# A change to a kernel

A Trainium2 kernel in raw Bass. Each change is traced through the code before it is run; then its result is given, and at the end why.

## The inputs

From the reference program:

~~~python
kernel_name = 'mk_adaln_ffn_d1_seqx_r8_59cd53'
~~~

The reference program's inputs, by name, type and shape:

~~~text
x: float32 [8, 128, 512]
itok_B_0_23: int32 [8]
L0_cond_W: float32 [512, 512]
L0_cond_b: float32 [512]
L0_cond_lora_As: float32 [32, 512, 16]
L0_cond_lora_Bs: float32 [32, 16, 512]
L0_ffn_W_base: float32 [512, 512]
L0_ffn_b_base: float32 [512]
L0_ffn_W_router: float32 [8, 512]
L0_ffn_A: float32 [8, 16, 512]
L0_ffn_B: float32 [8, 512, 16]
~~~

## The kernel

This version passes the check below.

~~~python
from contextlib import ExitStack
import concourse.bass as bass
from concourse import mybir
F32 = mybir.dt.float32
F32R = mybir.dt.float32r
BF16 = mybir.dt.bfloat16
I32 = mybir.dt.int32
U32 = mybir.dt.uint32
ALU = mybir.AluOpType
ACT = mybir.ActivationFunctionType
P = 128
D = 512
KB = D // P
NB = 8
R = 16
NE = 8
SLOTS = 32
IDLE = 28
SCALING = 2.0
WC = D + NE + NE * R
PAIRS = NB // 2
PT = 2 * P
AHEAD = 4
CH = D + WC
CB = CH + 4
NT = NE + NE * R
QB = 280
QA = D - QB
WA = NT + QA
COLS = [slice(0, QB), slice(QB, WC)]
W0_PIECES = [slice(D - P, D + QB), slice(D + QB, CB), slice(0, D - P)]
HSTEP = P + R
LROW, HROW, CROW = 2 * R, 4 * R, 6 * R
GK = CROW + 2
AW = R + WA + R
T0 = 512 - P
PARTS = [(b, s) for b in range(NB - 2) for s in range(2)] + [(NB - 2, 1), (NB - 1, 1), (NB - 2, 0), (NB - 1, 0)]
def nth(b, s):
    return PARTS.index((b, s)) + 1
def build(nc, x, xn_in, w, tbl, idx, bbase, bt, out):
    with ExitStack() as ctx:
        def sb(name, shape, dt=F32):
            return ctx.enter_context(nc.sbuf_tensor(name, shape, dt))
        def sem(name):
            return ctx.enter_context(nc.semaphore(name))
        wt = sb("wt", [P, KB, CB])
        xt = sb("xt", [P, PAIRS, KB, PT])
        xn = sb("xn", [P, NB, D])
        ab = sb("ab", [P, NB, 2, KB, R])
        btt = sb("btt", [P, D])
        idx_sb = sb("idx_sb", [1, NB], I32)
        wt_hi = sb("wt_hi", [P, KB, CH], F32R)
        wt_lo = sb("wt_lo", [P, KB, CH], F32R)
        x_hi = sb("x_hi", [P, PAIRS, KB, PT], F32R)
        x_lo = sb("x_lo", [P, PAIRS, KB, PT], F32R)
        as_hl = sb("as_hl", [P, NB, KB, 2, R], F32R)
        bs_hi = sb("bs_hi", [P, KB, NB, R], F32R)
        bs_lo = sb("bs_lo", [P, KB, NB, R], F32R)
        bt_hi = sb("bt_hi", [P, D], F32R)
        bt_lo = sb("bt_lo", [P, D], F32R)
        am = sb("am", [P, KB, 2, AW], F32R)
        bm = sb("bm", [P, KB, 2, QB], F32R)
        g_hl = sb("g_hl", [P, 2, WC], F32R)
        g_st = sb("g_st", [P, PAIRS, WC], F32R)
        bsum = sb("bsum", [P, WC])
        bsum_hl = sb("bsum_hl", [P, 2, WC], F32R)
        h_stack = sb("h_stack", [P, PAIRS, 2 * HSTEP])
        h_t = sb("h_t", [P, PAIRS, 2, P], F32R)
        top = sb("top", [P, PAIRS, 2, 8])
        top_at = sb("top_at", [P, PAIRS, 2, 8], U32)
        onehot = sb("onehot", [P, PAIRS, 2, 2, NE])
        diff = sb("diff", [P, PAIRS, 2, 2])
        wk = sb("wk", [P, PAIRS, 2, 2])
        whot = sb("whot", [P, PAIRS, 2, 2, NE])
        we = sb("we", [P, PAIRS, 2, NE])
        hw = sb("hw", [P, PAIRS, 2, P])
        hw_hi = sb("hw_hi", [P, NB, P], F32R)
        hw_lo = sb("hw_lo", [P, NB, P], F32R)
        ident = sb("ident", [P, P])
        ones = sb("ones", [P, P])
        ones_r = sb("ones_r", [P, P], F32R)
        iota = sb("iota", [P, NE])
        ps = ctx.enter_context(nc.psum_tensor("ps", [P, 8, 512], F32))
        G_BANK, C_BANK = 0, 2
        def first_bank(p):
            return 0 if p % 2 else 4
        def a_bank(b):
            return ps[:, first_bank(b // 2) + b % 2, :]
        def b_bank(b):
            return ps[:, first_bank(b // 2) + 2 + b % 2, :]
        def rt_at(b):
            return 0 if b % 2 else R
        def a_scratch(p):
            n = first_bank(p)
            return ps[:, n:n + 2, T0:]
        def b_scratch(p):
            n = first_bank(p) + 2
            return ps[:, n:n + 2, T0:]
        def across(p, even, odd, width):
            at = first_bank(p) * 512 + even
            step = 512 + odd - even
            flat = ps[:].rearrange("p b c -> p (b c)")
            return flat[:, at:at + 2 * step].rearrange("p (t c) -> p t c", t=2)[:, :, 0:width]
        w0_in = [sem(f"w0_in{n}") for n in range(len(W0_PIECES))]
        w_in = [sem(f"w_in{k}") for k in range(KB)]
        idx_in = sem("idx_in")
        ab_in = sem("ab_in")
        x_in = [sem(f"x_in{p}") for p in range(PAIRS)]
        xn_in_done = [sem(f"xn_in{p}") for p in range(PAIRS)]
        bt_in = sem("bt_in")
        bbase_in = sem("bbase_in")
        bsum_zero = sem("bsum_zero")
        const = sem("const")
        id_zero = sem("id_zero")
        ones_rounded = sem("ones_rounded")
        w0_hi_done = sem("w0_hi_done")
        w_hi_done = sem("w_hi_done")
        wc_hi_done = sem("wc_hi_done")
        w_lo_done = sem("w_lo_done")
        wc_lo_done = sem("wc_lo_done")
        ab_hi_done = sem("ab_hi_done")
        bs_lo_done = sem("bs_lo_done")
        as_lo_done = sem("as_lo_done")
        bt_hi_done = sem("bt_hi_done")
        bt_lo_done = sem("bt_lo_done")
        x_hi_done = sem("x_hi_done")
        x_lo_done = sem("x_lo_done")
        m_done = sem("m_done")
        m_hi_done = sem("m_hi_done")
        m_lo_done = sem("m_lo_done")
        bsum_done = sem("bsum_done")
        bsum_hi_done = sem("bsum_hi_done")
        bsum_lo_done = sem("bsum_lo_done")
        g_done = sem("g_done")
        g_hi_done = sem("g_hi_done")
        g_lo_done = sem("g_lo_done")
        c_done = sem("c_done")
        c_hi_done = sem("c_hi_done")
        c_lo_done = sem("c_lo_done")
        gst_in = [sem(f"gst_in{p}") for p in range(PAIRS)]
        cst_in = sem("cst_in")
        as_put = sem("as_put")
        a_done = sem("a_done")
        stack_done = sem("stack_done")
        ht_ps = sem("ht_ps")
        ht_done = sem("ht_done")
        ht_lo_done = sem("ht_lo_done")
        slot_done = sem("slot_done")
        diff_done = sem("diff_done")
        share_done = sem("share_done")
        hw_done = sem("hw_done")
        hwt_ps = sem("hwt_ps")
        hw_hi_done = sem("hw_hi_done")
        hw_lo_done = sem("hw_lo_done")
        dve_step = sem("dve_step")
        f_done = sem("f_done")
        out_ready = sem("out_ready")
        out_written = sem("out_written")
        block = ctx.enter_context(nc.Block())
        @block.sync
        def _(sp):
            for n in (0, 2):
                sp.dma_start(wt[:, 0, W0_PIECES[n]], w[:, 0, W0_PIECES[n]]).then_inc(w0_in[n], 16)
            for k in range(1, KB - 1):
                sp.dma_start(wt[:, k, :], w[:, k, :]).then_inc(w_in[k], 16)
            sp.dma_start(wt[:, KB - 1, :], w[:, KB - 1, :]).then_inc(w_in[KB - 1], 16)
            sp.dma_start(xt[:, 0], x[:, 0]).then_inc(x_in[0], 16)
            sp.wait_ge(idx_in, 16)
            for b in range(NB):
                slot = sp.value_load(idx_sb[0:1, b:b + 1], min_val=0, max_val=SLOTS - 1)
                sp.dma_start(ab[:, b].rearrange("p c k r -> p (c k r)"),
                             tbl[bass.ds(slot, 1)].rearrange("s p n -> (s p) n")).then_inc(ab_in, 16)
            sp.dma_start(xt[:, 1], x[:, 1]).then_inc(x_in[1], 16)
            sp.dma_start(btt[:], bt).then_inc(bt_in, 16)
            for p in range(2, PAIRS):
                sp.dma_start(xt[:, p], x[:, p]).then_inc(x_in[p], 16)
            for p in range(PAIRS):
                rows = slice(2 * R * p, 2 * R * (p + 1))
                if p == 0:
                    sp.wait_ge(g_hi_done, 2)
                sp.dma_start(g_st[0:LROW, p, :].bitcast(F32),
                             g_hl[rows, 0, :].bitcast(F32)).then_inc(gst_in[p], 16)
                sp.dma_start(g_st[HROW:CROW, p, :].bitcast(F32),
                             g_hl[rows, 0, :].bitcast(F32)).then_inc(gst_in[p], 16)
                if p == 0:
                    sp.wait_ge(g_lo_done, 2)
                sp.dma_start(g_st[LROW:HROW, p, :].bitcast(F32),
                             g_hl[rows, 1, :].bitcast(F32)).then_inc(gst_in[p], 16)
                if p == 0:
                    sp.wait_ge(c_hi_done, 2)
                    sp.wait_ge(c_lo_done, 2)
                    for i in range(2):
                        sp.dma_start(g_st[CROW + i:CROW + i + 1, :, :].bitcast(F32),
                                     bsum_hl[0:1, i:i + 1, :].bitcast(F32).to_broadcast([1, PAIRS, WC])
                                     ).then_inc(cst_in, 16)
            for p in range(PAIRS):
                sp.dma_start(xn[:, 2 * p:2 * p + 2, :],
                             xn_in[2 * p:2 * p + 2].rearrange("b p c -> p b c")).then_inc(xn_in_done[p], 16)
            for b in range(NB - 2):
                sp.wait_ge(out_ready, nth(b, 1))
                sp.dma_start(out[b], xn[:, b, :]).then_inc(out_written, 16)
            sp.wait_ge(out_ready, nth(NB - 1, 1))
            sp.dma_start(out[NB - 1, :, QB:D], xn[:, NB - 1, QB:D]).then_inc(out_written, 16)
            sp.wait_ge(out_ready, nth(NB - 2, 0))
            sp.dma_start(out[NB - 2], xn[:, NB - 2, :]).then_inc(out_written, 16)
            sp.wait_ge(out_ready, nth(NB - 1, 0))
            sp.dma_start(out[NB - 1, :, 0:QB], xn[:, NB - 1, 0:QB]).then_inc(out_written, 16)
            sp.wait_ge(out_written, 16 * (NB + 1))
        @block.gpsimd
        def _(pool):
            nc.gpsimd.memset(bsum[:], 0.0).then_inc(bsum_zero, 1)
            nc.gpsimd.memset(ident[:], 0.0).then_inc(id_zero, 1)
            nc.gpsimd.memset(ones[:], 1.0).then_inc(const, 1)
            nc.gpsimd.memset(h_stack[:], 0.0).then_inc(id_zero, 1)
            pool.wait_ge(id_zero, 2)
            nc.gpsimd.affine_select(out=ident[:], in_=ident[:], compare_op=ALU.not_equal, fill=1.0, base=0,
                                    pattern=[[-1, P]], channel_multiplier=1).then_inc(const, 1)
            for t in range(2):
                nc.gpsimd.memset(h_stack[:, :, t * P + CROW:t * P + GK], 1.0 / SCALING).then_inc(const, 1)
            nc.gpsimd.iota(iota[:], pattern=[[1, NE]], base=0, channel_multiplier=0,
                           allow_small_or_imprecise_dtypes=True).then_inc(const, 1)
            pool.wait_ge(const, 1)
            nc.gpsimd.tensor_copy(ones_r[:], ones[:]).then_inc(ones_rounded, 1)
            def x_split(p, n):
                pool.wait_ge(x_hi_done, 2 * p + n + 1)
                k = slice(2 * n, 2 * n + 2)
                nc.gpsimd.tensor_tensor(x_lo[:, p, k, :], xt[:, p, k, :], x_hi[:, p, k, :].bitcast(F32),
                                        ALU.subtract).then_inc(x_lo_done, 1)
            def put_adapter(b):
                if b >= 2:
                    pool.wait_ge(a_done, b - 1)
                at = AW - R if b % 2 else 0
                nc.gpsimd.tensor_copy(am[:, :, :, at:at + R], as_hl[:, b].bitcast(F32)).then_inc(as_put, 1)
            pool.wait_ge(bs_lo_done, 1)
            pool.wait_ge(ab_hi_done, 2)
            nc.gpsimd.tensor_tensor(as_hl[:, :, :, 1, :], ab[:, :, 0], as_hl[:, :, :, 0, :].bitcast(F32),
                                    ALU.subtract).then_inc(as_lo_done, 1)
            pool.wait_ge(as_lo_done, 1)
            put_adapter(0)
            put_adapter(1)
            for p in range(2):
                for n in range(2):
                    x_split(p, n)
            put_adapter(2)
            x_split(2, 0)
            put_adapter(3)
            x_split(2, 1)
            put_adapter(4)
            x_split(3, 0)
            put_adapter(5)
            x_split(3, 1)
            put_adapter(6)
            put_adapter(7)
        @block.scalar
        def _(act):
            def hi(dst, src):
                return nc.scalar.activation(dst, src, ACT.Copy)
            act.dma_start(idx_sb[:], idx).then_inc(idx_in, 16)
            act.dma_start(wt[:, 0, W0_PIECES[1]], w[:, 0, W0_PIECES[1]]).then_inc(w0_in[1], 16)
            act.wait_ge(bsum_zero, 1)
            act.dma_start(bsum[0:1, :], bbase).then_inc(bbase_in, 16)
            act.wait_ge(w0_in[0], 16)
            hi(wt_hi[:, 0, D:D + QB], wt[:, 0, D:D + QB]).then_inc(wc_hi_done, 1)
            act.wait_ge(w0_in[1], 16)
            hi(wt_hi[:, 0, D + QB:CH], wt[:, 0, D + QB:CH]).then_inc(wc_hi_done, 1)
            def w_high(k):
                act.wait_ge(w_in[k], 16)
                hi(wt_hi[:, k, D:CH], wt[:, k, D:CH]).then_inc(wc_hi_done, 1)
                hi(wt_hi[:, k, 0:D], wt[:, k, 0:D]).then_inc(w_hi_done, 1)
            def x_high(p):
                act.wait_ge(x_in[p], 16)
                for k in range(0, KB, 2):
                    hi(x_hi[:, p, k:k + 2, :], xt[:, p, k:k + 2, :]).then_inc(x_hi_done, 1)
            w_high(1)
            w_high(2)
            w_high(3)
            x_high(0)
            act.wait_ge(ab_in, 16 * NB)
            hi(bs_hi[:].rearrange("p k b r -> p b k r"), ab[:, :, 1]).then_inc(ab_hi_done, 1)
            hi(as_hl[:, :, :, 0, :], ab[:, :, 0]).then_inc(ab_hi_done, 1)
            act.wait_ge(bsum_done, KB)
            hi(bsum_hl[:, 0], bsum[:]).then_inc(bsum_hi_done, 1)
            for i in range(KB):
                act.wait_ge(m_done, i + 1)
                hi(bm[:, i, 0, :], ps[:, 2 * i, 0:QB]).then_inc(m_hi_done, 1)
                hi(am[:, i, 0, R:R + WA], ps[:, 2 * i + 1, 0:WA]).then_inc(m_hi_done, 1)
            x_high(1)
            act.wait_ge(bt_in, 16)
            nc.scalar.activation(bt_hi[:], btt[:], ACT.Copy, scale=SCALING).then_inc(bt_hi_done, 1)
            act.wait_ge(g_done, 1)
            for s, c in enumerate(COLS):
                hi(g_hl[:, 0, c], ps[:, G_BANK + s, 0:c.stop - c.start]).then_inc(g_hi_done, 1)
            act.wait_ge(c_done, 1)
            for s, c in enumerate(COLS):
                hi(bsum_hl[0:1, 0, c], ps[0:1, C_BANK + s, 0:c.stop - c.start]).then_inc(c_hi_done, 1)
            x_high(2)
            x_high(3)
            def stack_t(p):
                act.wait_ge(ht_ps, p + 1)
                nc.scalar.activation(h_t[0:GK, p], b_scratch(p)[0:GK], ACT.Copy,
                                     scale=SCALING).then_inc(ht_done, 1)
            def shares(p):
                act.wait_ge(diff_done, p + 1)
                nc.scalar.activation(wk[:, p], diff[:, p], ACT.Sigmoid).then_inc(share_done, 1)
            def weighted_hi(p):
                act.wait_ge(hwt_ps, p + 1)
                hi(hw_hi[:, 2 * p:2 * p + 2, :], a_scratch(p)).then_inc(hw_hi_done, 1)
            for p in range(PAIRS):
                stack_t(p)
                shares(p)
                weighted_hi(p)
        @block.vector
        def _(dve):
            steps = [0]
            def link(ins):
                steps[0] += 1
                ins.then_inc(dve_step, 1)
                dve.wait_ge(dve_step, steps[0])
            def lo(dst, src, high):
                return nc.vector.tensor_tensor(dst, src, high.bitcast(F32), ALU.subtract)
            for n, c in ((0, slice(D - P, D)), (2, slice(0, D - P))):
                dve.wait_ge(w0_in[n], 16)
                nc.vector.tensor_copy(wt_hi[:, 0, c], wt[:, 0, c]).then_inc(w0_hi_done, 1)
            def bias_sum(k):
                if k > 0:
                    dve.wait_ge(bsum_done, k)
                nc.vector.scalar_tensor_tensor(out=bsum[:], in0=wt[:, k, D:CH], scalar=wt[:, k, CH:CH + 1],
                                               in1=bsum[:], op0=ALU.mult, op1=ALU.add).then_inc(bsum_done, 1)
            for s, c in enumerate(COLS):
                dve.wait_ge(wc_hi_done, s + 1)
                c = slice(D + c.start, D + c.stop)
                lo(wt_lo[:, 0, c], wt[:, 0, c], wt_hi[:, 0, c]).then_inc(wc_lo_done, 1)
            dve.wait_ge(w0_hi_done, 2)
            lo(wt_lo[:, 0, 0:D], wt[:, 0, 0:D], wt_hi[:, 0, 0:D]).then_inc(w_lo_done, 1)
            for k in range(1, KB):
                dve.wait_ge(wc_hi_done, k + 2)
                lo(wt_lo[:, k, D:CH], wt[:, k, D:CH], wt_hi[:, k, D:CH]).then_inc(wc_lo_done, 1)
                dve.wait_ge(w_hi_done, k)
                lo(wt_lo[:, k, 0:D], wt[:, k, 0:D], wt_hi[:, k, 0:D]).then_inc(w_lo_done, 1)
                if k == 1:
                    dve.wait_ge(bbase_in, 16)
                bias_sum(k - 1)
            bias_sum(KB - 1)
            dve.wait_ge(ab_hi_done, 1)
            lo(bs_lo[:].rearrange("p k b r -> p b k r"), ab[:, :, 1],
               bs_hi[:].rearrange("p k b r -> p b k r")).then_inc(bs_lo_done, 1)
            for i in range(KB):
                if i == 2:
                    dve.wait_ge(bsum_hi_done, 1)
                    lo(bsum_hl[:, 1], bsum[:], bsum_hl[:, 0]).then_inc(bsum_lo_done, 1)
                dve.wait_ge(m_hi_done, 2 * i + 1)
                lo(bm[:, i, 1, :], ps[:, 2 * i, 0:QB], bm[:, i, 0, :]).then_inc(m_lo_done, 1)
                dve.wait_ge(m_hi_done, 2 * i + 2)
                lo(am[:, i, 1, R:R + WA], ps[:, 2 * i + 1, 0:WA], am[:, i, 0, R:R + WA]).then_inc(m_lo_done, 1)
            for s, c in enumerate(COLS):
                dve.wait_ge(g_hi_done, s + 1)
                lo(g_hl[:, 1, c], ps[:, G_BANK + s, 0:c.stop - c.start], g_hl[:, 0, c]).then_inc(g_lo_done, 1)
            for s, c in enumerate(COLS):
                dve.wait_ge(c_hi_done, s + 1)
                lo(bsum_hl[0:1, 1, c], ps[0:1, C_BANK + s, 0:c.stop - c.start],
                   bsum_hl[0:1, 0, c]).then_inc(c_lo_done, 1)
            dve.wait_ge(bt_hi_done, 1)
            nc.vector.scalar_tensor_tensor(out=bt_lo[:], in0=btt[:], scalar=SCALING, in1=bt_hi[:].bitcast(F32),
                                           op0=ALU.mult, op1=ALU.subtract).then_inc(bt_lo_done, 1)
            def stack(p):
                copies = h_stack[:, p].rearrange("p (t c) -> p t c", t=2)[:, :, 0:CROW]
                dve.wait_ge(a_done, 2 * p + 2)
                if p == 0:
                    dve.wait_ge(const, 5)
                nc.vector.tensor_copy(
                    copies.rearrange("p t (l c) -> p t l c", l=3)[:, :, :, 0:R],
                    across(p, 0, WA, R)[:, :, None, :].to_broadcast([P, 2, 3, R])).then_inc(stack_done, 1)
            def split(p):
                rows = slice(HROW, CROW)
                dve.wait_ge(ht_done, p + 1)
                nc.vector.scalar_tensor_tensor(
                    out=h_t[rows, p], in0=b_scratch(p)[rows], scalar=SCALING,
                    in1=h_t[rows, p].bitcast(F32), op0=ALU.mult, op1=ALU.subtract).then_inc(ht_lo_done, 1)
            def choose(p):
                logits = [a_bank(2 * p + t)[:, rt_at(t):rt_at(t) + NE] for t in range(2)]
                dve.wait_ge(slot_done, p + 1)
                for t in range(2):
                    link(nc.vector.max(top[:, p, t, :], logits[t]))
                nc.vector.tensor_tensor(diff[:, p], top[:, p, :, 0:2], top[:, p, :, 1::-1],
                                        ALU.subtract).then_inc(diff_done, 1)
                for t in range(2):
                    link(nc.vector.max_index(top_at[:, p, t, :], top[:, p, t, :], logits[t]))
                link(nc.vector.tensor_tensor(
                    onehot[:, p], iota[:, None, None, :].to_broadcast([P, 2, 2, NE]),
                    top_at[:, p, :, 0:2, None].to_broadcast([P, 2, 2, NE]), ALU.is_equal))
            def weigh(p):
                dve.wait_ge(share_done, p + 1)
                link(nc.vector.tensor_tensor(whot[:, p], onehot[:, p],
                                             wk[:, p, :, :, None].to_broadcast([P, 2, 2, NE]), ALU.mult))
                link(nc.vector.tensor_tensor(we[:, p], whot[:, p, :, 0, :], whot[:, p, :, 1, :], ALU.add))
                nc.vector.tensor_tensor(
                    hw[:, p].rearrange("p t (e r) -> p t e r", e=NE),
                    across(p, R + NE, NE, P).rearrange("p t (e r) -> p t e r", e=NE),
                    we[:, p, :, :, None].to_broadcast([P, 2, NE, R]), ALU.mult).then_inc(hw_done, 1)
            def weighted_lo(p):
                dve.wait_ge(hw_hi_done, p + 1)
                lo(hw_lo[:, 2 * p:2 * p + 2, :], a_scratch(p), hw_hi[:, 2 * p:2 * p + 2, :]).then_inc(hw_lo_done, 1)
            def finish(b, s):
                if nth(b, s) % 4 == 1:
                    dve.wait_ge(xn_in_done[b // 2], 16)
                at = rt_at(b) + NT
                c, src = ((slice(0, QB), b_bank(b)[:, 0:QB]), (slice(QB, D), a_bank(b)[:, at:at + QA]))[s]
                dve.wait_ge(f_done, nth(b, s))
                nc.vector.tensor_tensor(xn[:, b, c], src, xn[:, b, c], ALU.add).then_inc(out_ready, 1)
            def finish_block(b):
                finish(b, 0)
                finish(b, 1)
            stack(0)
            split(0)
            choose(0)
            weigh(0)
            stack(1)
            weighted_lo(0)
            split(1)
            choose(1)
            finish_block(0)
            weigh(1)
            finish_block(1)
            weighted_lo(1)
            stack(2)
            finish_block(2)
            split(2)
            finish_block(3)
            choose(2)
            weigh(2)
            stack(3)
            weighted_lo(2)
            split(3)
            choose(3)
            weigh(3)
            finish_block(4)
            weighted_lo(3)
            finish_block(5)
            finish(6, 1)
            finish(7, 1)
            finish(6, 0)
            finish(7, 0)
        @block.tensor
        def _(pe):
            mm = nc.tensor.matmul
            one = nc.const_aps.tensor(1.0, [P, P], BF16)
            for _ in range(IDLE):
                mm(ps[:, 7, 0:P], one, one, start=True, stop=True)
            def m_part(k, i, s, a, c, first=False, last=False):
                cols = COLS[s]
                return mm(ps[:, 2 * i + s, 0:cols.stop - cols.start], a[:, k, i * P:(i + 1) * P],
                          c[:, k, D + cols.start:D + cols.stop], start=first, stop=last)
            for k in range(KB - 1):
                if k == 0:
                    for s in range(2):
                        pe.wait_ge(wc_hi_done, s + 1)
                        for n, group in enumerate(((3,), (0, 1, 2))):
                            pe.wait_ge(w0_hi_done, n + 1)
                            for i in group:
                                m_part(k, i, s, wt_hi, wt_hi, first=True)
                else:
                    pe.wait_ge(w_hi_done, k)
                    pe.wait_ge(wc_hi_done, k + 2)
                    for s in range(2):
                        for i in range(KB):
                            m_part(k, i, s, wt_hi, wt_hi)
                pe.wait_ge(wc_lo_done, k + 2)
                for s in range(2):
                    for i in range(KB):
                        m_part(k, i, s, wt_hi, wt_lo)
                pe.wait_ge(w_lo_done, k + 1)
                for s in range(2):
                    for i in range(KB):
                        m_part(k, i, s, wt_lo, wt_hi)
            k = KB - 1
            pe.wait_ge(w_hi_done, KB - 1)
            pe.wait_ge(wc_hi_done, KB + 1)
            pe.wait_ge(wc_lo_done, KB + 1)
            pe.wait_ge(w_lo_done, KB)
            for i in range(KB):
                for s in range(2):
                    m_part(k, i, s, wt_hi, wt_hi)
                    m_part(k, i, s, wt_hi, wt_lo)
                    last = m_part(k, i, s, wt_lo, wt_hi, last=True)
                last.then_inc(m_done, 1)
            pe.wait_ge(ab_hi_done, 1)
            pe.wait_ge(bs_lo_done, 1)
            pe.wait_ge(m_lo_done, 2)
            for s, c in enumerate(COLS):
                for k in range(KB):
                    for n, (a, v) in enumerate(((bs_hi, wt_hi), (bs_hi, wt_lo), (bs_lo, wt_hi))):
                        last = mm(ps[:, G_BANK + s, 0:c.stop - c.start], a[:, k].rearrange("p b r -> p (b r)"),
                                  v[:, k, D + c.start:D + c.stop],
                                  start=(k == 0 and n == 0), stop=(k == KB - 1 and n == 2))
            last.then_inc(g_done, 1)
            pe.wait_ge(ones_rounded, 1)
            pe.wait_ge(bsum_hi_done, 1)
            pe.wait_ge(bsum_lo_done, 1)
            pe.wait_ge(m_lo_done, 4)
            for s, c in enumerate(COLS):
                for i in range(2):
                    last = mm(ps[:, C_BANK + s, 0:c.stop - c.start], ones_r[:], bsum_hl[:, i, c],
                              start=(i == 0), stop=(i == 1))
            last.then_inc(c_done, 1)
            def routed(b, rows=range(KB)):
                if b == 0:
                    pe.wait_ge(m_lo_done, 2 * KB)
                if b == 2:
                    pe.wait_ge(g_lo_done, 2)
                if rows[0] == 0:
                    if b % 2 == 0:
                        pe.wait_ge(x_hi_done, b + 2)
                        pe.wait_ge(x_lo_done, b + 2)
                    if b >= AHEAD:
                        pe.wait_ge(out_ready, nth(b - AHEAD, 1))
                    pe.wait_ge(as_put, b + 1)
                at = R if b % 2 else 0
                p, tok = b // 2, slice((b % 2) * P, (b % 2 + 1) * P)
                for i in rows:
                    for n, (v, level) in enumerate(((x_hi, 0), (x_hi, 1), (x_lo, 0))):
                        last = mm(a_bank(b)[:, 0:R + WA], v[:, p, i, tok], am[:, i, level, at:at + R + WA],
                                  start=(i == 0 and n == 0), stop=False, skip_group_check=True)
                if rows[-1] == KB - 1:
                    last.then_inc(a_done, 1)
            def plain(b):
                pe.wait_ge(ht_lo_done, b // 2 + 1)
                p, tok = b // 2, slice((b % 2) * P, (b % 2 + 1) * P)
                for i in range(KB):
                    for n, (v, level) in enumerate(((x_hi, 0), (x_hi, 1), (x_lo, 0))):
                        mm(b_bank(b)[:, 0:QB], v[:, p, i, tok], bm[:, i, level, :],
                           start=(i == 0 and n == 0), stop=False, skip_group_check=True)
            def stack_transpose(p):
                if p == 0:
                    pe.wait_ge(const, 2)
                if p == 1:
                    pe.wait_ge(c_lo_done, 2)
                pe.wait_ge(stack_done, p + 1)
                for t in range(2):
                    last = mm(b_bank(2 * p + t)[0:GK, T0:], h_stack[:, p, t * P:t * P + GK], ident[:],
                              is_transpose=True, start=True, stop=True, skip_group_check=True)
                last.then_inc(ht_ps, 1)
            def slots_routed(p):
                if p == 0:
                    pe.wait_ge(cst_in, 32)
                pe.wait_ge(ht_lo_done, p + 1)
                pe.wait_ge(gst_in[p], 48)
                for t in range(2):
                    at = rt_at(t)
                    last = mm(a_bank(2 * p + t)[:, at:at + WA], h_t[0:GK, p, t, :], g_st[0:GK, p, QB:WC],
                              start=False, stop=False, skip_group_check=True)
                last.then_inc(slot_done, 1)
            def slots_plain(b):
                mm(b_bank(b)[:, 0:QB], h_t[0:GK, b // 2, b % 2, :], g_st[0:GK, b // 2, 0:QB],
                   start=False, stop=False, skip_group_check=True)
            def weighted_transpose(p):
                pe.wait_ge(hw_done, p + 1)
                for t in range(2):
                    last = mm(a_bank(2 * p + t)[:, T0:], hw[:, p, t, :], ident[:],
                              is_transpose=True, start=False, stop=False, skip_group_check=True)
                last.then_inc(hwt_ps, 1)
            def experts(b, s):
                if b == 0 and s == 0:
                    pe.wait_ge(bt_hi_done, 1)
                    pe.wait_ge(bt_lo_done, 1)
                pe.wait_ge(hw_lo_done, b // 2 + 1)
                at = rt_at(b) + NT
                dst, c = ((b_bank(b)[:, 0:QB], slice(0, QB)), (a_bank(b)[:, at:at + QA], slice(QB, D)))[s]
                for n, (v, m) in enumerate(((hw_hi, bt_hi), (hw_hi, bt_lo), (hw_lo, bt_hi))):
                    last = mm(dst, v[:, b, :], m[:, c], start=False, stop=(n == 2), skip_group_check=True)
                last.then_inc(f_done, 1)
            def experts_block(b):
                experts(b, 0)
                experts(b, 1)
            routed(0)
            routed(1)
            routed(2, range(0, 2))
            stack_transpose(0)
            routed(2, range(2, KB))
            slots_routed(0)
            routed(3)
            plain(0)
            weighted_transpose(0)
            stack_transpose(1)
            plain(1)
            slots_plain(0)
            slots_plain(1)
            slots_routed(1)
            experts_block(0)
            experts_block(1)
            plain(2)
            plain(3)
            slots_plain(2)
            slots_plain(3)
            routed(4)
            weighted_transpose(1)
            routed(5)
            experts_block(2)
            stack_transpose(2)
            experts_block(3)
            routed(6, range(0, 2))
            slots_routed(2)
            routed(6, range(2, KB))
            routed(7)
            weighted_transpose(2)
            stack_transpose(3)
            plain(4)
            slots_routed(3)
            plain(5)
            slots_plain(4)
            slots_plain(5)
            experts_block(4)
            experts_block(5)
            weighted_transpose(3)
            plain(6)
            experts(6, 1)
            experts(7, 1)
            slots_plain(6)
            experts(6, 0)
            plain(7)
            slots_plain(7)
            experts(7, 0)
def kernel(**inputs):
    import numpy as np
    import concourse.bacc as bacc
    from concourse.bass_utils import run_bass_kernel_spmd
    def a(name):
        return np.asarray(inputs[name])
    def blocks(m):
        return m.reshape(m.shape[0] // P, P, m.shape[1]).transpose(1, 0, 2)
    x = a("x").reshape(PAIRS, PT, KB, P).transpose(3, 0, 2, 1)
    wb, b_base = a("L0_ffn_W_base"), a("L0_ffn_b_base")
    wc = np.concatenate([wb[:QB], a("L0_ffn_W_router"), a("L0_ffn_A").reshape(NE * R, D), wb[QB:]])
    bias = np.repeat(a("L0_cond_b").reshape(KB, P).T[:, :, None], CB - CH, axis=2)
    w = np.concatenate([blocks(a("L0_cond_W")), blocks(wc.T), bias], axis=2)
    by_slot = [m.reshape(SLOTS, KB, P, R).transpose(0, 2, 1, 3).reshape(SLOTS, P, KB * R)
               for m in (a("L0_cond_lora_As"), a("L0_cond_lora_Bs").transpose(0, 2, 1))]
    arrays = {
        "x_t": x,
        "x_n": a("x"),
        "w_chunks": w,
        "adapters": np.concatenate(by_slot, axis=2),
        "slots": a("itok_B_0_23").reshape(1, NB),
        "b_base": np.concatenate([b_base[:QB], np.zeros(NT, b_base.dtype), b_base[QB:]]).reshape(1, WC),
        "b_t": a("L0_ffn_B").transpose(0, 2, 1).reshape(NE * R, D),
    }
    arrays = {k: np.ascontiguousarray(v) for k, v in arrays.items()}
    nc = bacc.Bacc("TRN2", target_bir_lowering=False, num_devices=1)
    args = [nc.dram_tensor(k, v.shape, mybir.dt.from_np(v.dtype), kind="ExternalInput").ap()
            for k, v in arrays.items()]
    args.append(nc.dram_tensor("out_n", (NB, P, D), F32, kind="ExternalOutput").ap())
    build(nc, *args)
    got = run_bass_kernel_spmd(nc, [arrays], core_ids=[0]).results[0]["out_n"]
    return np.asarray(got)
~~~

## The check

Each version is built for the chip and then run in the instruction-level simulator with its race detector on. The run must end, and the outputs must be finite and agree with the reference within bounds. A version can fail by a data race, a semaphore race, a deadlock, NaN or inf, wrong values, a read of memory that it has not written, or a refusal by the build. The simulator fills memory that was never written with NaN and refuses most reads of bytes that still belong to an earlier tile.

## Change 1, to the kernel above

~~~diff
--- before.py
+++ after.py
@@ -29,8 +29,8 @@
 WA = NT + QA
 COLS = [slice(0, QB), slice(QB, WC)]
 W0_PIECES = [slice(D - P, D + QB), slice(D + QB, CB), slice(0, D - P)]
-HSTEP = P + R
-LROW, HROW, CROW = 2 * R, 4 * R, 6 * R
+Q = 32
+LROW, HROW, CROW = Q, 2 * Q, 3 * Q
 GK = CROW + 2
 AW = R + WA + R
 T0 = 512 - P
@@ -45,7 +45,7 @@
             return ctx.enter_context(nc.semaphore(name))
         wt = sb("wt", [P, KB, CB])
         xt = sb("xt", [P, PAIRS, KB, PT])
-        xn = sb("xn", [P, NB, D])
+        xn = xt[:].rearrange("p a k t -> p (a k t)").rearrange("p (b c) -> p b c", b=NB)
         ab = sb("ab", [P, NB, 2, KB, R])
         btt = sb("btt", [P, D])
         idx_sb = sb("idx_sb", [1, NB], I32)
@@ -61,11 +61,11 @@
         am = sb("am", [P, KB, 2, AW], F32R)
         bm = sb("bm", [P, KB, 2, QB], F32R)
         g_hl = sb("g_hl", [P, 2, WC], F32R)
-        g_st = sb("g_st", [P, PAIRS, WC], F32R)
+        g_st = sb("g_st", [GK, NB, WC], F32R)
         bsum = sb("bsum", [P, WC])
         bsum_hl = sb("bsum_hl", [P, 2, WC], F32R)
-        h_stack = sb("h_stack", [P, PAIRS, 2 * HSTEP])
-        h_t = sb("h_t", [P, PAIRS, 2, P], F32R)
+        h_tr = ab[:].rearrange("p b l k r -> p (b l k r)").rearrange("p (b c) -> p b c", b=NB)[0:Q]
+        h_t = sb("h_t", [GK, NB, P], F32R)
         top = sb("top", [P, PAIRS, 2, 8])
         top_at = sb("top_at", [P, PAIRS, 2, 8], U32)
         onehot = sb("onehot", [P, PAIRS, 2, 2, NE])
@@ -92,9 +92,6 @@
             return 0 if b % 2 else R
         def a_scratch(p):
             n = first_bank(p)
-            return ps[:, n:n + 2, T0:]
-        def b_scratch(p):
-            n = first_bank(p) + 2
             return ps[:, n:n + 2, T0:]
         def across(p, even, odd, width):
             at = first_bank(p) * 512 + even
@@ -137,12 +134,13 @@
         c_done = sem("c_done")
         c_hi_done = sem("c_hi_done")
         c_lo_done = sem("c_lo_done")
-        gst_in = [sem(f"gst_in{p}") for p in range(PAIRS)]
+        gst_in = sem("gst_in")
+        gst_zero = sem("gst_zero")
+        ht_zero = sem("ht_zero")
         cst_in = sem("cst_in")
         as_put = sem("as_put")
         a_done = sem("a_done")
-        stack_done = sem("stack_done")
-        ht_ps = sem("ht_ps")
+        turned = sem("turned")
         ht_done = sem("ht_done")
         ht_lo_done = sem("ht_lo_done")
         slot_done = sem("slot_done")
@@ -174,26 +172,21 @@
             sp.dma_start(btt[:], bt).then_inc(bt_in, 16)
             for p in range(2, PAIRS):
                 sp.dma_start(xt[:, p], x[:, p]).then_inc(x_in[p], 16)
+            def by_block(level):
+                return g_hl[:, level, :].bitcast(F32).rearrange("(b r) w -> r b w", b=NB)
+            sp.wait_ge(gst_zero, 1)
+            sp.wait_ge(g_hi_done, 2)
+            sp.dma_start(g_st[0:R].bitcast(F32), by_block(0)).then_inc(gst_in, 16)
+            sp.dma_start(g_st[HROW:HROW + R].bitcast(F32), by_block(0)).then_inc(gst_in, 16)
+            sp.wait_ge(g_lo_done, 2)
+            sp.dma_start(g_st[LROW:LROW + R].bitcast(F32), by_block(1)).then_inc(gst_in, 16)
+            sp.wait_ge(c_hi_done, 2)
+            sp.wait_ge(c_lo_done, 2)
+            for i in range(2):
+                sp.dma_start(g_st[CROW + i:CROW + i + 1, :, :].bitcast(F32),
+                             bsum_hl[0:1, i:i + 1, :].bitcast(F32).to_broadcast([1, NB, WC])).then_inc(cst_in, 16)
             for p in range(PAIRS):
-                rows = slice(2 * R * p, 2 * R * (p + 1))
-                if p == 0:
-                    sp.wait_ge(g_hi_done, 2)
-                sp.dma_start(g_st[0:LROW, p, :].bitcast(F32),
-                             g_hl[rows, 0, :].bitcast(F32)).then_inc(gst_in[p], 16)
-                sp.dma_start(g_st[HROW:CROW, p, :].bitcast(F32),
-                             g_hl[rows, 0, :].bitcast(F32)).then_inc(gst_in[p], 16)
-                if p == 0:
-                    sp.wait_ge(g_lo_done, 2)
-                sp.dma_start(g_st[LROW:HROW, p, :].bitcast(F32),
-                             g_hl[rows, 1, :].bitcast(F32)).then_inc(gst_in[p], 16)
-                if p == 0:
-                    sp.wait_ge(c_hi_done, 2)
-                    sp.wait_ge(c_lo_done, 2)
-                    for i in range(2):
-                        sp.dma_start(g_st[CROW + i:CROW + i + 1, :, :].bitcast(F32),
-                                     bsum_hl[0:1, i:i + 1, :].bitcast(F32).to_broadcast([1, PAIRS, WC])
-                                     ).then_inc(cst_in, 16)
-            for p in range(PAIRS):
+                sp.wait_ge(x_lo_done, 2 * p + 2)
                 sp.dma_start(xn[:, 2 * p:2 * p + 2, :],
                              xn_in[2 * p:2 * p + 2].rearrange("b p c -> p b c")).then_inc(xn_in_done[p], 16)
             for b in range(NB - 2):
@@ -211,16 +204,16 @@
             nc.gpsimd.memset(bsum[:], 0.0).then_inc(bsum_zero, 1)
             nc.gpsimd.memset(ident[:], 0.0).then_inc(id_zero, 1)
             nc.gpsimd.memset(ones[:], 1.0).then_inc(const, 1)
-            nc.gpsimd.memset(h_stack[:], 0.0).then_inc(id_zero, 1)
-            pool.wait_ge(id_zero, 2)
+            pool.wait_ge(id_zero, 1)
             nc.gpsimd.affine_select(out=ident[:], in_=ident[:], compare_op=ALU.not_equal, fill=1.0, base=0,
                                     pattern=[[-1, P]], channel_multiplier=1).then_inc(const, 1)
-            for t in range(2):
-                nc.gpsimd.memset(h_stack[:, :, t * P + CROW:t * P + GK], 1.0 / SCALING).then_inc(const, 1)
             nc.gpsimd.iota(iota[:], pattern=[[1, NE]], base=0, channel_multiplier=0,
                            allow_small_or_imprecise_dtypes=True).then_inc(const, 1)
             pool.wait_ge(const, 1)
             nc.gpsimd.tensor_copy(ones_r[:], ones[:]).then_inc(ones_rounded, 1)
+            nc.gpsimd.memset(h_t[0:CROW].bitcast(F32), 0.0).then_inc(ht_zero, 1)
+            nc.gpsimd.memset(h_t[CROW:GK].bitcast(F32), 1.0).then_inc(ht_zero, 1)
+            nc.gpsimd.memset(g_st[0:CROW].bitcast(F32), 0.0).then_inc(gst_zero, 1)
             def x_split(p, n):
                 pool.wait_ge(x_hi_done, 2 * p + n + 1)
                 k = slice(2 * n, 2 * n + 2)
@@ -295,10 +288,13 @@
                 hi(bsum_hl[0:1, 0, c], ps[0:1, C_BANK + s, 0:c.stop - c.start]).then_inc(c_hi_done, 1)
             x_high(2)
             x_high(3)
-            def stack_t(p):
-                act.wait_ge(ht_ps, p + 1)
-                nc.scalar.activation(h_t[0:GK, p], b_scratch(p)[0:GK], ACT.Copy,
-                                     scale=SCALING).then_inc(ht_done, 1)
+            def turned_hi(p):
+                if p == 0:
+                    act.wait_ge(ht_zero, 2)
+                act.wait_ge(turned, 8 * p + 8)
+                for at in (0, LROW):
+                    nc.scalar.activation(h_t[at:at + R, 2 * p:2 * p + 2], h_tr[0:R, 2 * p:2 * p + 2], ACT.Copy,
+                                         scale=SCALING).then_inc(ht_done, 1)
             def shares(p):
                 act.wait_ge(diff_done, p + 1)
                 nc.scalar.activation(wk[:, p], diff[:, p], ACT.Sigmoid).then_inc(share_done, 1)
@@ -306,7 +302,7 @@
                 act.wait_ge(hwt_ps, p + 1)
                 hi(hw_hi[:, 2 * p:2 * p + 2, :], a_scratch(p)).then_inc(hw_hi_done, 1)
             for p in range(PAIRS):
-                stack_t(p)
+                turned_hi(p)
                 shares(p)
                 weighted_hi(p)
         @block.vector
@@ -362,20 +358,24 @@
             dve.wait_ge(bt_hi_done, 1)
             nc.vector.scalar_tensor_tensor(out=bt_lo[:], in0=btt[:], scalar=SCALING, in1=bt_hi[:].bitcast(F32),
                                            op0=ALU.mult, op1=ALU.subtract).then_inc(bt_lo_done, 1)
-            def stack(p):
-                copies = h_stack[:, p].rearrange("p (t c) -> p t c", t=2)[:, :, 0:CROW]
+            def turn(p):
                 dve.wait_ge(a_done, 2 * p + 2)
                 if p == 0:
-                    dve.wait_ge(const, 5)
-                nc.vector.tensor_copy(
-                    copies.rearrange("p t (l c) -> p t l c", l=3)[:, :, :, 0:R],
-                    across(p, 0, WA, R)[:, :, None, :].to_broadcast([P, 2, 3, R])).then_inc(stack_done, 1)
+                    dve.wait_ge(as_lo_done, 1)
+                for t in range(2):
+                    at = WA if t else 0
+                    for q in range(0, P, Q):
+                        nc.vector.transpose(h_tr[:, 2 * p + t, q:q + Q],
+                                            a_bank(2 * p + t)[q:q + Q, at:at + Q]).then_inc(turned, 1)
             def split(p):
-                rows = slice(HROW, CROW)
-                dve.wait_ge(ht_done, p + 1)
+                if p == 0:
+                    dve.wait_ge(ht_zero, 2)
+                dve.wait_ge(turned, 8 * p + 8)
+                dve.wait_ge(ht_done, 2 * p + 1)
                 nc.vector.scalar_tensor_tensor(
-                    out=h_t[rows, p], in0=b_scratch(p)[rows], scalar=SCALING,
-                    in1=h_t[rows, p].bitcast(F32), op0=ALU.mult, op1=ALU.subtract).then_inc(ht_lo_done, 1)
+                    out=h_t[HROW:HROW + R, 2 * p:2 * p + 2], in0=h_tr[0:R, 2 * p:2 * p + 2], scalar=SCALING,
+                    in1=h_t[0:R, 2 * p:2 * p + 2].bitcast(F32), op0=ALU.mult,
+                    op1=ALU.subtract).then_inc(ht_lo_done, 1)
             def choose(p):
                 logits = [a_bank(2 * p + t)[:, rt_at(t):rt_at(t) + NE] for t in range(2)]
                 dve.wait_ge(slot_done, p + 1)
@@ -410,11 +410,11 @@
             def finish_block(b):
                 finish(b, 0)
                 finish(b, 1)
-            stack(0)
+            turn(0)
             split(0)
             choose(0)
             weigh(0)
-            stack(1)
+            turn(1)
             weighted_lo(0)
             split(1)
             choose(1)
@@ -422,13 +422,13 @@
             weigh(1)
             finish_block(1)
             weighted_lo(1)
-            stack(2)
+            turn(2)
             finish_block(2)
             split(2)
             finish_block(3)
             choose(2)
             weigh(2)
-            stack(3)
+            turn(3)
             weighted_lo(2)
             split(3)
             choose(3)
@@ -507,6 +507,7 @@
                     pe.wait_ge(m_lo_done, 2 * KB)
                 if b == 2:
                     pe.wait_ge(g_lo_done, 2)
+                    pe.wait_ge(c_lo_done, 2)
                 if rows[0] == 0:
                     if b % 2 == 0:
                         pe.wait_ge(x_hi_done, b + 2)
@@ -523,36 +524,28 @@
                 if rows[-1] == KB - 1:
                     last.then_inc(a_done, 1)
             def plain(b):
-                pe.wait_ge(ht_lo_done, b // 2 + 1)
                 p, tok = b // 2, slice((b % 2) * P, (b % 2 + 1) * P)
                 for i in range(KB):
                     for n, (v, level) in enumerate(((x_hi, 0), (x_hi, 1), (x_lo, 0))):
                         mm(b_bank(b)[:, 0:QB], v[:, p, i, tok], bm[:, i, level, :],
                            start=(i == 0 and n == 0), stop=False, skip_group_check=True)
-            def stack_transpose(p):
-                if p == 0:
-                    pe.wait_ge(const, 2)
-                if p == 1:
-                    pe.wait_ge(c_lo_done, 2)
-                pe.wait_ge(stack_done, p + 1)
-                for t in range(2):
-                    last = mm(b_bank(2 * p + t)[0:GK, T0:], h_stack[:, p, t * P:t * P + GK], ident[:],
-                              is_transpose=True, start=True, stop=True, skip_group_check=True)
-                last.then_inc(ht_ps, 1)
             def slots_routed(p):
                 if p == 0:
                     pe.wait_ge(cst_in, 32)
+                    pe.wait_ge(gst_in, 48)
+                pe.wait_ge(ht_done, 2 * p + 2)
                 pe.wait_ge(ht_lo_done, p + 1)
-                pe.wait_ge(gst_in[p], 48)
                 for t in range(2):
                     at = rt_at(t)
-                    last = mm(a_bank(2 * p + t)[:, at:at + WA], h_t[0:GK, p, t, :], g_st[0:GK, p, QB:WC],
+                    last = mm(a_bank(2 * p + t)[:, at:at + WA], h_t[:, 2 * p + t, :], g_st[:, 2 * p + t, QB:WC],
                               start=False, stop=False, skip_group_check=True)
                 last.then_inc(slot_done, 1)
             def slots_plain(b):
-                mm(b_bank(b)[:, 0:QB], h_t[0:GK, b // 2, b % 2, :], g_st[0:GK, b // 2, 0:QB],
+                mm(b_bank(b)[:, 0:QB], h_t[:, b, :], g_st[:, b, 0:QB],
                    start=False, stop=False, skip_group_check=True)
             def weighted_transpose(p):
+                if p == 0:
+                    pe.wait_ge(const, 2)
                 pe.wait_ge(hw_done, p + 1)
                 for t in range(2):
                     last = mm(a_bank(2 * p + t)[:, T0:], hw[:, p, t, :], ident[:],
@@ -574,13 +567,11 @@
             routed(0)
             routed(1)
             routed(2, range(0, 2))
-            stack_transpose(0)
             routed(2, range(2, KB))
             slots_routed(0)
             routed(3)
             plain(0)
             weighted_transpose(0)
-            stack_transpose(1)
             plain(1)
             slots_plain(0)
             slots_plain(1)
@@ -595,14 +586,12 @@
             weighted_transpose(1)
             routed(5)
             experts_block(2)
-            stack_transpose(2)
             experts_block(3)
             routed(6, range(0, 2))
             slots_routed(2)
             routed(6, range(2, KB))
             routed(7)
             weighted_transpose(2)
-            stack_transpose(3)
             plain(4)
             slots_routed(3)
             plain(5)
~~~

### Trace

1. Hunks in order:
 - Constants: `Q = 32`, LROW/HROW/CROW = 32/64/96, GK = 98; HSTEP removed.
 - `xn` becomes a view of `xt`.
 - `g_st` becomes [98, 8, 648]; `h_stack` goes; `h_tr` is a view of `ab` on partitions 0..31; `h_t` becomes [98, 8, 128].
 - `b_scratch` goes.
 - Semaphores: single `gst_in`, new `gst_zero`, `ht_zero`, `turned`; `stack_done` and `ht_ps` go.
 - SP: three whole-g_st loads through `by_block`, two constant rows, and an `x_lo_done` wait before each xn load.
 - Pool: h_stack memsets go; h_t and g_st memsets arrive.
 - ACT: `turned_hi` replaces `stack_t`.
 - DVE: `turn` replaces `stack`; `split` reads h_tr.
 - PE: `stack_transpose` goes; waits move into `routed`, `slots_routed` and `weighted_transpose`.

2. Space. xn gives back 16384 bytes per partition and h_stack 4608. g_st grows from 10368 to 20736. h_t stays at 4096. The total shrinks.

3. Can xn overwrite xt early? Both are 4096 floats per partition, and pair p is floats 1024p..1024p+1023 in both. The xn load for p waits `x_lo_done >= 2p+2`, reached by x_split(p,1). Both splits of p wait on x_hi_done (2p+1 and 2p+2), so ACT's reads of xt are finished too. p=0 waits 2, p=1 waits 4, p=3 waits 8. For p=3 the pool first passes put_adapter(5), which needs a_done 4, that is routed(3); routed(3) needs no out_ready. This closes without a cycle.

4. Can h_tr overwrite ab early? ab has 8·2·4·16 = 1024 floats, matching 8·128. Its readers are the two ACT copies, DVE bs_lo and Pool as_lo. `turn(0)` waits `as_lo_done 1`, and as_lo itself waits bs_lo_done 1 and ab_hi_done 2. Closed.

5. Counters. turned rises 8 per pair; waits are 8, 16, 24, 32. ht_done rises 2 per pair: split waits 2p+1 (the rows 0:16 copy it reads), PE waits 2p+2. gst_in reaches 48 from three DMAs and the wait is for all 48. cst_in reaches 32. gst_zero and ht_zero match their memsets. No count is ambiguous.

6. Was `const 5` also guarding iota for DVE? choose(0) reads iota and no const wait remains on DVE. However as_lo follows iota on Pool, and turn(0) waits as_lo_done. The Trainium skill says each Q7 core goes through instructions in turn and completion needs all eight cores, so iota has landed. ident is guarded by `const 2` in weighted_transpose(0): ones and then affine_select give 1 and 2. Closed.

7. PSUM reuse. plain(0) loses its ht_lo_done wait; its bank 6 was M's, and routed(0) waits m_lo_done 8. plain(2) and plain(3) write banks 2 and 3, the C banks; routed(2) now waits c_lo_done 2. plain(4) in bank 6 follows routed(4), which waits out_ready for block 0; plain(5) follows routed(5). slots_routed(0) writes banks 4 and 5 after ht_done 2, hence after the turns. No collision was found.

8. Values of the stack. Rows 0:16 hold h hi × G hi, rows 32:48 h hi × G lo, rows 64:80 h lo × G hi, and rows 96 and 97 are 1 × C hi/lo. Gap rows are 0 × 0 through the memsets. Starts 0, 32, 64 and 96 are quadrant starts. split's two SBUF inputs both start at partition 0. The h_t memsets write 0.0 and 1.0 through a bitcast under an F32R name; those values are exact, though whether the builder accepts that producer is not shown.

9. How does `by_block` address SBUF? `rearrange("(b r) w -> r b w", b=NB)` on g_hl gives dim 0: step one partition, count 16; dim 1: step 16 partitions, count 8; then w. A row of g_hl is 2·648 = 1296 elements, so dim 1 steps 20736 elements. The Trainium skill (DMA: Bandwidth & Descriptors) says an SBUF-side DMA pattern whose non-leading dim steps whole partitions takes the partition from dim 0 only and applies the later step inside that partition's row. For b=1 that is 82944 bytes further on; for b=7 it is 580608 bytes, beyond the 224 KiB partition. On the chip, only b=0 gets its G. A simulator that indexes flat would hide this. The finding stays open as an out-of-bounds access or wrong values.

10. What does each transpose read in PSUM? WA = 136 + 232 = 368. `at = WA if t else 0`.
 - t=0: bank 4 columns 0..31. routed(0) wrote columns 0..383. All written; rows 16..31 of h_tr are surplus.
 - t=1: bank 5 columns 368..399. routed(1) wrote `[:, 0:R + WA]`, columns 0..383. Columns 384..399 remain to be accounted for.

11. Who wrote bank 5 columns 384..399 before turn(0)? M used bank 2·2+1 = 5, columns 0..367. The idle matmuls used bank 7, columns 0..127. G used banks 0 and 1, C banks 2 and 3. The scratch at T0 = 384 of a_bank(1) is first written by weighted_transpose(0), which waits hw_done 1, reached only after turn(0), split(0), choose(0) and weigh(0). So four transposes on partitions 0..31 up to 96..127 read 16 columns that nothing has written.

12. Does anything consume them? They land in h_tr rows 16..31, while ACT and split read `h_tr[0:R]`. They never reach the output, so outputs would not carry them. The check nevertheless fails a read of unwritten memory, and the simulator holds NaN there. The removed code read h through `across(p, 0, WA, R)`, only 16 columns wide, so it never touched this range. turn(1) repeats this in bank 1, columns 384..399: M and G covered 0..367 there and routed(3) covers 0..383. For p=2 and p=3 the scratch has been written by weighted_transpose(0) and (1).

13. Weighing. Semaphores, aliases and bank reuse close. Two faults remain. The by_block source pattern comes first in time, and its effect depends on whether partition steps in later dims are modelled. The turn(0) read of bank 5 columns 384..399 occurs on every schedule. The forecast is a refused read of unwritten memory, with NaN on the way, wrong values or a build refusal as less likely forms.

Verdict before the run: it reads memory that it has not written, or goes out of bounds (chance of passing: 19 in 100).

### Result

The version was refused by the build.

~~~text
AssertionError: Cannot rearrange SBTensorHandle or PSumTensorHandle across different partitions
  line 640, in kernel: build(nc, *args)
  line 158, in build: @block.sync
  line 179, in _: sp.dma_start(g_st[0:R].bitcast(F32), by_block(0)).then_inc(gst_in, 16)
  line 176, in by_block: return g_hl[:, level, :].bitcast(F32).rearrange("(b r) w -> r b w", b=NB)
~~~

## Trying a fix

Step 9 found the fault: `by_block` steps whole partitions in a later dim, and `rearrange("(b r) w -> r b w")` on `g_hl` is refused. One load per block is needed, so `gst_in` reaches 384. Steps 10 to 12 found the unwritten columns 384..399, zeroed here too.

~~~diff
--- before.py
+++ after.py
@@ -173,12 +173,14 @@
             for p in range(2, PAIRS):
                 sp.dma_start(xt[:, p], x[:, p]).then_inc(x_in[p], 16)
-            def by_block(level):
-                return g_hl[:, level, :].bitcast(F32).rearrange("(b r) w -> r b w", b=NB)
+            def by_block(at, level):
+                for b in range(NB):
+                    sp.dma_start(g_st[at:at + R, b, :].bitcast(F32),
+                                 g_hl[b * R:(b + 1) * R, level, :].bitcast(F32)).then_inc(gst_in, 16)
             sp.wait_ge(gst_zero, 1)
             sp.wait_ge(g_hi_done, 2)
-            sp.dma_start(g_st[0:R].bitcast(F32), by_block(0)).then_inc(gst_in, 16)
-            sp.dma_start(g_st[HROW:HROW + R].bitcast(F32), by_block(0)).then_inc(gst_in, 16)
+            by_block(0, 0)
+            by_block(HROW, 0)
             sp.wait_ge(g_lo_done, 2)
-            sp.dma_start(g_st[LROW:LROW + R].bitcast(F32), by_block(1)).then_inc(gst_in, 16)
+            by_block(LROW, 1)
             sp.wait_ge(c_hi_done, 2)
             sp.wait_ge(c_lo_done, 2)
@@ -363,4 +365,6 @@
                 if p == 0:
                     dve.wait_ge(as_lo_done, 1)
+                if p < 2:
+                    link(nc.vector.memset(a_bank(2 * p + 1)[:, T0:T0 + R], 0.0))
                 for t in range(2):
                     at = WA if t else 0
@@ -533,5 +537,5 @@
                 if p == 0:
                     pe.wait_ge(cst_in, 32)
-                    pe.wait_ge(gst_in, 48)
+                    pe.wait_ge(gst_in, 3 * NB * 16)
                 pe.wait_ge(ht_done, 2 * p + 2)
                 pe.wait_ge(ht_lo_done, p + 1)
~~~

Each load now takes 16 consecutive partitions of `g_hl`, and 24 increments of 16 give exactly the awaited 384. The memset follows `a_done`, precedes the next PE write to that bank, and `link` orders it before the transposes. The open risks are the `h_t` and `g_st` memsets through a bitcast, which the build may refuse as F32R producers, and the PSUM-sourced transposes. Passing is likelier than not. Chance of passing: 62 in 100.

The patched version failed with a data race.

~~~text
RaceCondition: Serialization hazard (Pool instruction with Q7 core 6 writing SBUF partitions 96-111 then Pool instruction with Q7 core 0 writing SBUF partitions 96-111): the earlier instruction is Pool instruction #11 and engine Pool is only synchronized with Pool instructions through #7 when the current instruction issues; two Q7 cores both reading, or both writing, the same 16 SBUF partitions at the same time can corrupt data and hang the Pool engine (seen on trn2 hardware). Make the Pool engine wait for the earlier instruction's completion before it issues the current one.
Earlier instruction:
I-244 :  PL TensorCopy wait:S[const]>=1 out=[dt.float32r@ones_r_set:[[128, 128], [1, 128]]] in=[dt.float32@ones_set:[[128, 128], [1, 128]]]  update:S[ones_rounded]++1
Current instruction:
[cut]
~~~

### A second try, on top of the first

The first fault is gone: the version builds, and a Pool hazard that the refusal hid now shows. Pool instruction #11, the copy into `ones_r`, covers 128 partitions, so its core 6 writes 96-111. The current instruction is cut; it is likely `memset(h_t[CROW:GK])`. Cores are counted from an operand's start partition, and CROW is 96, so core 0 writes partitions 96 and 97. Pool waited only for `const`, synchronized through #7. Change 1 set it off by adding that memset. The same slip lies ahead: the `as_hl` subtract puts core 6 on 96-111 again and waits for no Pool instruction. A repair must order both sides or keep one core there. Filling `h_t` from partition 0 with 1.0, then rows 0..95 with 0.0, does the latter.

~~~diff
--- before.py
+++ after.py
@@ -214,6 +214,7 @@
             pool.wait_ge(const, 1)
             nc.gpsimd.tensor_copy(ones_r[:], ones[:]).then_inc(ones_rounded, 1)
+            nc.gpsimd.memset(h_t[:].bitcast(F32), 1.0).then_inc(ht_zero, 1)
+            pool.wait_ge(ht_zero, 1)
             nc.gpsimd.memset(h_t[0:CROW].bitcast(F32), 0.0).then_inc(ht_zero, 1)
-            nc.gpsimd.memset(h_t[CROW:GK].bitcast(F32), 1.0).then_inc(ht_zero, 1)
             nc.gpsimd.memset(g_st[0:CROW].bitcast(F32), 0.0).then_inc(gst_zero, 1)
             def x_split(p, n):
~~~

Both memsets start at partition 0, so core 6 alone serves 96-111 in every Pool instruction, and the hazard closes on both sides. The added wait orders the overwrite of rows 0..95; `ht_zero` still ends at 2, which ACT and DVE await, and rows 96 and 97 keep 1.0. The remaining risk lies in what the race hid: the transposes out of PSUM, the zeroed columns, and the aliases of `xt` and `ab`. Chance of passing: 77 in 100.

The patched version passed the check.

The pass confirms both tries together. The patched version was not run on a chip. The plain slices and the refilled `h_t` cure the two reported faults; no run tested the zeroed columns alone. Given up are three whole loads, now 24, and waits are added on Pool and in `turn`. The second try inferred the cut instruction; no other fits, since `memset(h_t[CROW:GK])` is the only Pool instruction there whose operand starts at partition 96. Its "waited only for `const`" is false: `pool.wait_ge(id_zero, 1)` comes earlier.

## Why change 1 failed

The build's assertion decides the first case: a view of an `SBTensorHandle`, as `g_hl` is here, may not rearrange across partitions. The old loads took plain slices, `g_hl[rows, 0, :]`. The old Pool operands all started at partition 0. Change 1 itself is refused by the build, so no program of it exists and nothing of it reaches a chip. The version of the first try does build, and the message reports its hazard as one seen on trn2 hardware.

The trace in hindsight. Step 9 recounted the strides correctly but assumed that the view would be built and only later mis-addressed. Whether a view that splits dim 0 of an SBUF tensor can be made had to be asked first. Step 13 then ranked a build refusal among the less likely forms, although the build precedes any simulated read.

Step 13 also counted two remaining faults and so missed the Pool hazard. Step 6 holds for iota: each Q7 core goes through its instructions in turn. But that orders one core only with itself, and the trace did not ask where two cores meet. Step 8 checked that 96 is a quadrant start, but not which core serves an operand that starts there.

The forecast rested on step 11. Its count of bank 5 columns 384 to 399 holds, but no run read them in `turn(0)` without the memset of the first try, so the outcome of that read is not shown.

To carry over. When it adds a `rearrange` on an SBUF or PSUM tensor, check that the partition dimension stays whole and first; a view of an `SBTensorHandle` or `PSumTensorHandle` that rearranges across partitions, as `by_block` did, is refused at build, before any unwritten read can matter. When it adds a Pool operand whose start partition differs from that of other Pool operands, recount which core serves which partitions.
